# A change to a kernel

A Trainium2 kernel in Tile for eight cores. Each change is traced through the code before it is run; then its result is given, and at the end why.

## The inputs

From the reference program:

~~~python
kernel_name = 'mk_decoder_preln_d1_seqx_r4_526f86'
~~~

The reference program's inputs, by name, type and shape, before any split over the cores:

~~~text
x: bfloat16 [4, 512, 512]
ctx_2048: bfloat16 [4, 512, 512]
L0_attn_Wq: bfloat16 [512, 512]
L0_attn_Wk: bfloat16 [128, 512]
L0_attn_Wv: bfloat16 [128, 512]
L0_attn_Wo: bfloat16 [512, 512]
L0_ffn_w_gate: bfloat16 [2048, 512]
L0_ffn_w_up: bfloat16 [2048, 512]
L0_ffn_w_down: bfloat16 [512, 2048]
~~~

## The kernel

This version passes the check below.

~~~python
import numpy as np
from concourse import bass, mybir
from concourse.masks import make_identity
BF = mybir.dt.bfloat16
F32 = mybir.dt.float32
I8 = mybir.dt.int8
ACT = mybir.ActivationFunctionType
ALU = mybir.AluOpType
AX = mybir.AxisListType
MANUAL = {mybir.EngineType.PE}
GROUPS = [list(range(8))]
NEG = -1e30
MAGIC = 12582912.0
EPS = 1e-5
def input_shard_spec():
    c8 = ("core_a", "core_b", "hbm")
    return {
        "x": (("core_a", "core_b"), None, None),
        "ctx_2048": (("core_a", "core_b"), None, None),
        "L0_ffn_w_gate": (c8, None),
        "L0_ffn_w_up": (c8, None),
        "L0_ffn_w_down": (None, c8),
    }
def kernel(tc, ins, outs):
    nc = tc.nc
    out = outs[0]
    V, S, G, T_ = nc.vector, nc.scalar, nc.gpsimd, nc.tensor
    from contextlib import ExitStack
    with ExitStack() as es:
        cp = es.enter_context(tc.sbuf_pool(name="const", bufs=1))
        wk = es.enter_context(tc.sbuf_pool(name="work", bufs=2))
        w1 = es.enter_context(tc.sbuf_pool(name="work1", bufs=1))
        pp = es.enter_context(tc.sbuf_pool(name="probs", bufs=4))
        ps_x = es.enter_context(tc.psum_pool(name="ps_x", bufs=2))
        ps_s = es.enter_context(tc.psum_pool(name="ps_s", bufs=2))
        ps_o = es.enter_context(tc.psum_pool(name="ps_o", bufs=1))
        ps_m = es.enter_context(tc.psum_pool(name="ps_m", bufs=1))
        xn = cp.tile([128, 4, 512], BF, name="xn")
        for t in range(4):
            (nc.sync if t % 2 == 0 else nc.scalar).dma_start(
                out=xn[:, t], in_=ins["x"][0, t * 128:(t + 1) * 128, :])
        wnat = {}
        for n, q in (("L0_attn_Wq", nc.sync), ("L0_attn_Wk", nc.scalar), ("L0_attn_Wv", nc.scalar)):
            o = ins[n].shape[0]
            wnat[n] = cp.tile([128, o // 128, 512], BF, name=n)
            q.dma_start(out=wnat[n][:], in_=ins[n][:, :].rearrange("(t p) i -> p t i", p=128))
        fw = cp.tile([128, 3, 1024], BF, name="fw")
        nc.scalar.dma_start(out=fw[:, 0].rearrange("p (t i) -> p t i", t=2),
                            in_=ins["L0_ffn_w_gate"][:, :].rearrange("(t p) i -> p t i", p=128))
        nc.sync.dma_start(out=fw[:, 1].rearrange("p (t i) -> p t i", t=2),
                          in_=ins["L0_ffn_w_up"][:, :].rearrange("(t p) i -> p t i", p=128))
        nc.scalar.dma_start(out=fw[:, 2].rearrange("p (t i) -> p t i", t=4),
                            in_=ins["L0_ffn_w_down"][:, :].rearrange("(t p) i -> p t i", p=128))
        wo = cp.tile([128, 4, 512], BF, name="wo")
        nc.sync.dma_start(out=wo[:], in_=ins["L0_attn_Wo"][:, :].rearrange("(t p) i -> p t i", p=128))
        pid = nc.partition_id()
        par = pid % 2
        xo = cp.tile([128, 2, 512], BF, name="xo")
        co = cp.tile([128, 2, 512], BF, name="co")
        for dst, src in ((xo, ins["x"]), (co, ins["ctx_2048"])):
            v = src[0, :, :].rearrange("(t s w p) f -> s w p t f", t=2, s=2, w=2)
            for s in range(2):
                nc.sync.dma_start(out=dst[64 * s:64 * s + 64, :, :], in_=v[s, bass.ds(par, 1)])
        ident = cp.tile([128, 128], BF, name="ident")
        make_identity(nc, ident[:])
        nhalf = cp.tile([128, 4], F32, name="nhalf")
        G.memset(nhalf[:], -0.5)
        wqT = cp.tile([128, 4, 4, 8, 32], BF, name="wqT")
        V.memset(wqT[:].rearrange("p k j g d -> p (k j g d)").bitcast(F32), 0.0)
        wkT = cp.tile([128, 4, 8, 32], BF, name="wkT")
        V.memset(wkT[:].rearrange("p k g d -> p (k g d)").bitcast(F32), 0.0)
        ones = cp.tile([128, 128], F32, name="ones")
        V.memset(ones[:], 1.0)
        ones_b = cp.tile([128, 128], BF, name="ones_b")
        V.memset(ones_b[:], 1.0)
        d32 = cp.tile([128, 32], BF, name="d32")
        G.tensor_tensor(d32[:], ident[:, 0:32], ident[:, 32:64], ALU.add)
        G.tensor_tensor(d32[:], d32[:], ident[:, 64:96], ALU.add)
        G.tensor_tensor(d32[:], d32[:], ident[:, 96:128], ALU.add)
        big = cp.tile([128, 2, 192], BF, name="big")
        G.memset(big[:].rearrange("p a b -> p (a b)").bitcast(F32), 0.0)
        for i in range(4):
            v = big[32 * i:32 * i + 32]
            G.affine_select(out=v, in_=v, compare_op=ALU.is_ge, fill=NEG, base=64,
                            pattern=[[32, 2], [-1, 192]], channel_multiplier=1)
        def layernorm_stats(src, n, tag):
            st = wk.tile([128, n, 6], F32, name="st" + tag)
            mv = wk.tile([128, n, 2], F32, name="mv" + tag)
            rs = wk.tile([128, n], F32, name="rs" + tag)
            for t in range(n):
                V.bn_stats(st[:, t], src(t))
                V.bn_aggr(mv[:, t], st[:, t])
            G.tensor_scalar(rs[:], mv[:, :, 1], EPS, None, ALU.add)
            G.tensor_tensor(rs[:], rs[:], nhalf[:, 0:n], ALU.pow)
            return mv, rs
        xl = cp.tile([128, 4, 512], BF, name="xl")
        xlT = cp.tile([128, 4, 512], BF, name="xlT")
        bq = cp.tile([128, 192], BF, name="bq")
        mq = cp.tile([128, 512], BF, name="mq")
        e16 = cp.tile([1, 4, 32], BF, name="e16")
        onerow = cp.tile([1, 512], BF, name="onerow")
        mv, rs = layernorm_stats(lambda t: xn[:, t], 4, "a")
        sel = cp.tile([128, 2, 4, 64], BF, name="sel")
        G.memset(sel[:].rearrange("p a b c -> p (a b c)").bitcast(F32), 0.0)
        for rb in range(2):
            G.tensor_copy(sel[:, rb, :, 32 * rb:32 * rb + 32], d32[:].unsqueeze(1).to_broadcast([128, 4, 32]))
        mk = cp.tile([128, 2, 128], BF, name="mk")
        G.tensor_copy(mk[:], big[:, :, bass.ds(64 - par * 64, 128)])
        G.memset(e16[:], 0.0)
        G.memset(e16[:, :, 16:17], 1.0)
        G.memset(onerow[:], 1.0)
        mxh = [cp.tile([128, 2, 2, 2, 4, 32], BF, name="mxh%d" % T) for T in range(2)]
        for T in range(2):
            G.memset(mxh[T][:].rearrange("p a b c d e -> p (a b c d e)").bitcast(F32), 0.0)
        G.memset(bq[:].bitcast(F32), 0.0)
        for i in range(2):
            v = bq[64 * i:64 * i + 64]
            G.affine_select(out=v, in_=v, compare_op=ALU.is_ge, fill=NEG, base=64,
                            pattern=[[-1, 192]], channel_multiplier=1)
        G.memset(mq[:].bitcast(F32), 0.0)
        G.tensor_copy(mq[:, 384:512], bq[:, bass.ds(64 - par * 64, 128)])
        vp = cp.tile([128, 4, 8, 17], BF, name="vp")
        G.memset(vp[:, :, :, 16:17], 1.0)
        vT = cp.tile([128, 2, 4, 2, 65], BF, name="vT")
        G.memset(vT[:, :, :, :, 64:65], 1.0)
        for k in range(4):
            pt = ps_x.tile([128, 4, 128], BF, name="x")
            for ob in range(4):
                T_.transpose(pt[:, ob], wnat["L0_attn_Wq"][:, ob, k * 128:(k + 1) * 128], ident[:])
            S.copy(wqT[:, k, :, :, 0:16].rearrange("p j g d -> p g j d"),
                          pt[:].rearrange("p b (g j d) -> p (b g) j d", g=2, j=4))
        pt = ps_x.tile([128, 4, 128], BF, name="x")
        for k in range(4):
            T_.transpose(pt[:, k], wnat["L0_attn_Wk"][:, 0, k * 128:(k + 1) * 128], ident[:])
        S.copy(wkT[:, :, :, 0:16], pt[:].rearrange("p k (g d) -> p k g d", d=16))
        wvT = cp.tile([128, 4, 128], BF, name="wvT")
        pt = ps_x.tile([128, 4, 128], BF, name="x")
        for k in range(4):
            T_.transpose(pt[:, k], wnat["L0_attn_Wv"][:, 0, k * 128:(k + 1) * 128], ident[:])
        S.copy(wvT[:], pt[:])
        for t in range(4):
            V.tensor_scalar(xl[:, t], xn[:, t], mv[:, t, 0:1], rs[:, t:t + 1], ALU.subtract, ALU.mult)
            pt = ps_s.tile([128, 4, 128], BF, name="s")
            for k in range(4):
                T_.transpose(pt[:, k], xl[:, t, k * 128:(k + 1) * 128], ident[:])
            V.tensor_copy(xlT[:, :, t * 128:(t + 1) * 128], pt[:])
        qT = [cp.tile([128, 4, 4, 64], BF, name="qT%d" % s) for s in range(2)]
        kT = [cp.tile([128, 512], BF, name="kT%d" % s) for s in range(2)]
        own = xlT[:].rearrange("p k (t w q) -> p k t w q", t=4, w=2)
        def qk(s):
            pm = ps_m.tile([128, 512], F32, name="mm")
            for k in range(4):
                T_.matmul(pm[:], wkT[:, k, 4 * s:4 * s + 4, :], xlT[:, k, :], start=(k == 0), stop=False)
            T_.matmul(pm[:], e16[:].rearrange("p c d -> p (c d)"), onerow[:], start=False, stop=True)
            S.copy(kT[s][:], pm[:])
            yield
            pm = ps_s.tile([128, 4, 4, 64], F32, name="s")
            for jj in range(4):
                for k in range(4):
                    T_.matmul(pm[:, jj], wqT[:, k, jj, 4 * s:4 * s + 4, :], own[:, k, :, bass.ds(par, 1), :],
                              start=(k == 0), stop=(k == 3))
                if jj % 2:
                    (V.tensor_copy if jj == 1 else S.copy)(
                        qT[s][:, :, jj - 1:jj + 1, :].rearrange("p t j q -> p j t q"), pm[:, jj - 1:jj + 1])
                yield
        woT = cp.tile([128, 4, 512], BF, name="woT")
        def v_and_rest():
            pm = ps_m.tile([128, 4, 128], F32, name="mm")
            for t in range(4):
                for k in range(4):
                    T_.matmul(pm[:, t], xlT[:, k, t * 128:(t + 1) * 128], wvT[:, k], start=(k == 0), stop=(k == 3))
            S.copy(vp[:, :, :, 0:16], pm[:].rearrange("p t (g d) -> p t g d", d=16))
            yield
            for T in range(2):
                pt = ps_s.tile([128, 4, 128], BF, name="s")
                for nb in range(4):
                    T_.transpose(pt[:, nb], co[:, T, nb * 128:(nb + 1) * 128], ident[:])
                S.copy(vT[:, T, :, :, 0:64], pt[:].rearrange("p n (h c) -> p n h c", h=2))
                yield
            for k in range(4):
                pt = ps_s.tile([128, 4, 128], BF, name="s")
                for ob in range(4):
                    T_.transpose(pt[:, ob], wo[:, ob, k * 128:(k + 1) * 128], ident[:])
                S.copy(woT[:, k].rearrange("p (b o) -> p b o", b=4), pt[:])
                yield
        def max_pass(T, s, res):
            for t2 in range(2):
                t = 2 * T + t2
                W = (t + 1) * 128
                npk = 2 if t < 2 else 1
                for jp0 in range(0, 2, npk):
                    for c in range(4):
                        r = slice(32 * c, 32 * c + 32)
                        st = ps_x.tile([128, npk, W], F32, name="x")
                        for i in range(npk):
                            T_.matmul(st[:, i], qT[s][r, t, 2 * (jp0 + i):2 * (jp0 + i) + 2, :],
                                      kT[s][r, 0:W], start=True, stop=(T == 1))
                            for rb in range(2 if T == 0 else 0):
                                T_.matmul(st[:, i, W - 128:W], sel[r, rb, 0:2, :], mk[r, rb, :],
                                          start=False, stop=(rb == 1))
                        if T == 0:
                            V.tensor_reduce(mxh[T][:, s, t2, jp0:jp0 + npk, c, 16], st[:], axis=AX.X,
                                            op=ALU.max, negate=True)
                        else:
                            jk = wk.tile([128, 512], BF, name="jk")
                            V.tensor_tensor_reduce(jk[:, 0:W], st[:, 0], mq[:, 512 - W:512], -1.0, 3e38,
                                                   ALU.add, ALU.min, mxh[T][:, s, t2, jp0, c, 16:17])
                        yield
            q2 = wk.tile([128, 2, 4, 64], BF, name="q2_%d" % s)
            pt = ps_m.tile([128, 4, 128], BF, name="mm")
            for t2 in range(2):
                for jp in range(2):
                    T_.transpose(pt[:, t2 * 2 + jp], mxh[T][:, s, t2, jp].rearrange("p c d -> p (c d)"), ident[:])
            V.tensor_tensor(q2[:].rearrange("p t j q -> p (t j q)"), pt[:].rearrange("p a b -> p (a b)"),
                            qT[s][:, 2 * T:2 * T + 2].rearrange("p t j q -> p (t j q)"), ALU.add)
            res[s] = q2
            yield
        def exp_pass(T, s, res, on):
            q2 = res[s]
            ot = ps_o.tile([128, 4, 4, 17], F32, name="o")
            state = {"first": True}
            last = 2 * T + 1
            def pv(k, cs, pr):
                for i, c in enumerate(cs):
                    g = 4 * s + c
                    for j in range(4):
                        if k < last:
                            T_.matmul(ot[:, c, j, :], pr[:, i, j * 128:j * 128 + 128], vp[:, k, g, :],
                                      start=state["first"], stop=False, skip_group_check=True)
                        else:
                            T_.matmul(ot[64:128, c, j, :], pr[:, i, j * 64:j * 64 + 64], vp[:, k, g, :],
                                      start=False, stop=True, skip_group_check=True)
                        state["first"] = False
            pend = []
            for k in range(2 * T + 2):
                for c0 in range(0, 4, 2):
                    cs = (c0, c0 + 1)
                    rr = [slice(32 * c, 32 * c + 32) for c in cs]
                    ks = slice(k * 128, (k + 1) * 128)
                    st = ps_s.tile([128, 2, 512], F32, name="s")
                    pr = pp.tile([128, 2, 512], BF, name="p")
                    if k < last:
                        sv = st[:].rearrange("p i (j t q) -> p i j t q", j=4, t=2)
                        for i, r in enumerate(rr):
                            T_.matmul(sv[:, i], kT[s][r, ks], q2[r].rearrange("p t j q -> p j t q"),
                                      start=True, stop=(k < last - 1))
                        for rb in range(2 if k == last - 1 else 0):
                            for i, r in enumerate(rr):
                                T_.matmul(sv[:, i, :, 0, :], mk[r, rb, :], sel[r, rb], start=False, stop=(rb == 1))
                        S.activation(pr[:], st[:], ACT.Exp, scale=0.25)
                    else:
                        for i, r in enumerate(rr):
                            T_.matmul(st[:, i, 0:256], kT[s][r, ks], q2[r, 1], start=True, stop=False)
                        for rb in range(2):
                            for i, r in enumerate(rr):
                                T_.matmul(st[:, i, 0:256], mk[r, rb, :], sel[r, rb], start=False, stop=(rb == 1))
                        S.activation(pr[:, :, 0:256], st[:, :, 0:256], ACT.Exp, scale=0.25)
                    pend.append((k, cs, pr))
                    yield
                    if len(pend) > 2:
                        pv(*pend.pop(0))
                        yield
            while pend:
                pv(*pend.pop(0))
                yield
            ov = ot[:].rearrange("p c j d -> p (c j) d")
            rr = wk.tile([128, 16], F32, name="rr")
            V.reciprocal(rr[:], ov[:, :, 16])
            V.tensor_tensor(on[:, s * 256:(s + 1) * 256].rearrange("p (a d) -> p a d", d=16), ov[:, :, 0:16],
                            rr[:].unsqueeze(2).to_broadcast([128, 16, 16]), ALU.mult)
            yield
        x3 = cp.tile([128, 2, 512], F32, name="x3")
        def cross(T, on):
            pt = ps_m.tile([128, 4, 128], BF, name="mm")
            for k in range(4):
                T_.transpose(pt[:, k], on[:, k * 128:(k + 1) * 128], ident[:])
            oT = wk.tile([128, 4, 128], BF, name="oT")
            S.copy(oT[:], pt[:])
            yield
            pm = ps_m.tile([128, 512], F32, name="mm")
            for k in range(4):
                T_.matmul(pm[:], oT[:, k], woT[:, k], start=(k == 0), stop=(k == 3))
            x2 = wk.tile([128, 512], F32, name="x2")
            V.tensor_tensor(x2[:], pm[:], xo[:, T], ALU.add)
            mv, rs = layernorm_stats(lambda _: x2[:], 1, "b")
            qx = wk.tile([128, 512], BF, name="qx")
            V.tensor_scalar(qx[:], x2[:], mv[:, 0, 0:1], rs[:, 0:1], ALU.subtract, ALU.mult)
            yield
            yield
            yield
            rs2 = [slice(0, 64), slice(64, 128)]
            nm = wk.tile([128, 2, 4], F32, name="nm")
            dg = w1.tile([128, 2, 4, 128], BF, name="dg")
            for mb in range(4):
                sts = [ps_x.tile([128, 512], F32, name="x") for _ in range(2)]
                for hh in range(2):
                    T_.matmul(sts[hh][:], qx[rs2[hh], mb * 128:(mb + 1) * 128], co[rs2[hh], T, :], start=True, stop=True)
                for hh in range(2):
                    V.tensor_reduce(nm[:, hh, mb:mb + 1], sts[hh][:], axis=AX.X, op=ALU.max, negate=True)
                    V.tensor_scalar(dg[:, hh, mb], ident[:], nm[:, hh, mb:mb + 1], None, ALU.mult)
                yield
            prs = []
            for nb in range(4):
                st = ps_s.tile([128, 2, 512], F32, name="s")
                pr = pp.tile([128, 2, 512], BF, name="p")
                for hh in range(2):
                    T_.matmul(st[:, hh], co[rs2[hh], T, nb * 128:(nb + 1) * 128], qx[rs2[hh], :], start=True, stop=False)
                for hh in range(2):
                    T_.matmul(st[:, hh], ones_b[:], dg[:, hh], start=False, stop=True)
                S.activation(pr[:], st[:], ACT.Exp, scale=0.125)
                prs.append(pr)
                yield
            rn = wk.tile([128, 4, 2, 64], BF, name="rn")
            for hh in range(2):
                ot = ps_o.tile([128, 4, 65], F32, name="o")
                for mb in range(4):
                    for nb in range(4):
                        T_.matmul(ot[:, mb], prs[nb][:, hh, mb * 128:mb * 128 + 128], vT[:, T, nb, hh],
                                  start=(nb == 0), stop=(nb == 3))
                rx = wk.tile([128, 4], F32, name="rx")
                V.reciprocal(rx[:], ot[:, :, 64])
                V.tensor_tensor(rn[:, :, hh], ot[:, :, 0:64], rx[:].unsqueeze(2).to_broadcast([128, 4, 64]), ALU.mult)
                yield
            pt = ps_m.tile([128, 4, 128], BF, name="mm")
            for mb in range(4):
                T_.transpose(pt[:, mb], rn[:, mb].rearrange("p h c -> p (h c)"), ident[:])
            V.tensor_tensor(x3[:, T], x2[:], pt[:].rearrange("p a b -> p (a b)"), ALU.add)
            yield
        wq_all = cp.tile([128, 3, 8, 1024], BF, name="wq_all")
        wq_mine = cp.tile([128, 3, 1024], BF, name="wq_mine")
        fwT = cp.tile([128, 3, 1024], BF, name="fwT")
        asum = cp.tile([128, 4], F32, name="asum")
        G.memset(asum[:], 0.0)
        tot_all = cp.tile([128, 8, 4], F32, name="tot_all")
        wsc = cp.tile([128, 4], F32, name="wsc")
        thr = cp.tile([128, 2, 4], F32, name="thr")
        def w_sum():
            junk = w1.tile([128, 1024], BF, name="junk")
            for m in range(3):
                S.activation(junk[:], fw[:, m], ACT.Abs, accum_out=asum[:, m:m + 1])
            pm = ps_m.tile([128, 4], F32, name="mm")
            T_.matmul(pm[:], ones[:], asum[:], start=True, stop=True)
            tot = cp.tile([128, 4], F32, name="tot")
            V.tensor_copy(tot[:], pm[:])
            with tc.collective(replica_groups=GROUPS, shared_outs=[tot_all[:]], sems=1, stream="tot") as cc:
                (recv,) = cc.sems
                inc = cc.remote_dma_broadcast_einops(tot_all[:], tot[:], remote_sem=recv, repeat="R p f -> S p R f")
                cc.wait_inc(recv, inc, acquire=[tot_all[:]])
            yield
        def w_transpose():
            for m in range(3):
                if m < 2:
                    pt = ps_s.tile([128, 4, 2, 128], BF, name="s")
                    for k in range(4):
                        for ob in range(2):
                            T_.transpose(pt[:, k, ob], fw[:, m, ob * 512 + k * 128:ob * 512 + (k + 1) * 128], ident[:])
                else:
                    pt = ps_s.tile([128, 2, 4, 128], BF, name="s")
                    for ii in range(2):
                        for ob in range(4):
                            T_.transpose(pt[:, ii, ob], fw[:, m, ob * 256 + ii * 128:ob * 256 + (ii + 1) * 128], ident[:])
                S.copy(fwT[:, m], pt[:].rearrange("p a b c -> p (a b c)"))
                yield
        def w_ternary():
            V.tensor_reduce(wsc[:], tot_all[:].rearrange("p r f -> p f r"), axis=AX.X, op=ALU.add)
            V.tensor_scalar(wsc[:], wsc[:], 1.0 / 1048576.0, EPS, ALU.mult, ALU.add)
            V.tensor_scalar(thr[:, 0], wsc[:], 0.5, None, ALU.mult)
            V.tensor_scalar(thr[:, 1], wsc[:], -0.5, None, ALU.mult)
            for m in range(3):
                neg = w1.tile([128, 1024], BF, name="neg")
                V.tensor_scalar(neg[:], fwT[:, m], thr[:, 1, m:m + 1], None, ALU.is_lt)
                V.tensor_scalar(wq_mine[:, m], fwT[:, m], thr[:, 0, m:m + 1], None, ALU.is_gt)
                V.tensor_tensor(wq_mine[:, m], wq_mine[:, m], neg[:], ALU.subtract)
                with tc.collective(replica_groups=GROUPS, shared_outs=[wq_all[:, m]], sems=1, stream="w%d" % m) as cc:
                    (recv,) = cc.sems
                    inc = cc.remote_dma_broadcast_einops(wq_all[:, m], wq_mine[:, m], remote_sem=recv,
                                                         repeat="R p f -> S p R f")
                    cc.wait_inc(recv, inc, acquire=[wq_all[:, m]])
                yield
        def ffn(T):
            mv, rs = layernorm_stats(lambda _: x3[:, T], 1, "c")
            xl3 = w1.tile([128, 512], F32, name="xl3")
            V.tensor_scalar(xl3[:], x3[:, T], mv[:, 0, 0:1], rs[:, 0:1], ALU.subtract, ALU.mult)
            sc = wk.tile([128, 8], F32, name="sc")
            V.tensor_reduce(sc[:, 0:1], xl3[:], axis=AX.X, op=ALU.max, apply_absolute_value=True)
            V.tensor_scalar(sc[:, 1:2], sc[:, 0:1], 1.0 / 127.0, EPS, ALU.mult, ALU.add)
            V.reciprocal(sc[:, 2:3], sc[:, 1:2])
            xq8 = wk.tile([128, 512], I8, name="xq8")
            xq = wk.tile([128, 512], BF, name="xq")
            V.tensor_scalar(xq8[:], xl3[:], sc[:, 2:3], None, ALU.mult)
            V.tensor_copy(xq[:], xq8[:])
            V.tensor_scalar(sc[:, 3:4], sc[:, 1:2], wsc[:, 0:1], 0.5, ALU.mult, ALU.mult)
            V.scalar_tensor_tensor(sc[:, 4:5], sc[:, 1:2], wsc[:, 1:2], sc[:, 3:4], ALU.mult, ALU.mult)
            yield
            pt = ps_m.tile([128, 4, 128], BF, name="mm")
            for k in range(4):
                T_.transpose(pt[:, k], xq[:, k * 128:(k + 1) * 128], ident[:])
            xqT = wk.tile([128, 4, 128], BF, name="xqT")
            S.copy(xqT[:], pt[:])
            h = wk.tile([128, 4, 512], BF, name="h")
            am = wk.tile([128, 4], F32, name="am")
            for oc in range(4):
                gu = []
                st2 = ps_s.tile([128, 2, 512], F32, name="s")
                for m in range(2):
                    st = st2[:, m]
                    w = wq_all[:, m].rearrange("p r (k o) -> p k r o", k=4)
                    for k in range(4):
                        T_.matmul(st, xqT[:, k], w[:, k, 2 * oc:2 * oc + 2, :], start=(k == 0), stop=(k == 3))
                    gu.append(st)
                th = w1.tile([128, 512], F32, name="th")
                S.activation(th[:], gu[0], ACT.Tanh, scale=sc[:, 3:4])
                a = wk.tile([128, 512], F32, name="a")
                V.scalar_tensor_tensor(a[:], th[:], 1.0, gu[0], ALU.add, ALU.mult)
                V.scalar_tensor_tensor(h[:, oc], a[:], sc[:, 4:5], gu[1], ALU.mult, ALU.mult)
                V.tensor_reduce(am[:, oc:oc + 1], h[:, oc], axis=AX.X, op=ALU.max, apply_absolute_value=True)
                yield
            V.tensor_reduce(sc[:, 5:6], am[:], axis=AX.X, op=ALU.max)
            V.tensor_scalar(sc[:, 6:7], sc[:, 5:6], 1.0 / 127.0, EPS, ALU.mult, ALU.add)
            V.reciprocal(sc[:, 7:8], sc[:, 6:7])
            dsc = wk.tile([128, 1], F32, name="dsc")
            V.tensor_scalar(dsc[:], sc[:, 6:7], wsc[:, 2:3], None, ALU.mult)
            hqT = wk.tile([128, 16, 128], BF, name="hqT")
            pm = ps_o.tile([128, 512], F32, name="o")
            for oc in range(5):
                if oc < 4:
                    h8 = wk.tile([128, 512], I8, name="h8")
                    hq = wk.tile([128, 512], BF, name="hq")
                    V.tensor_scalar(h8[:], h[:, oc], sc[:, 7:8], None, ALU.mult)
                    (G if oc % 2 else V).tensor_copy(hq[:], h8[:])
                    pt = ps_x.tile([128, 4, 128], BF, name="x")
                    for k in range(4):
                        T_.transpose(pt[:, k], hq[:, k * 128:(k + 1) * 128], ident[:])
                    S.copy(hqT[:, oc * 4:oc * 4 + 4], pt[:])
                if oc > 0:
                    for i in range(oc * 4 - 4, oc * 4):
                        T_.matmul(pm[:], hqT[:, i], wq_all[:, 2, i // 2, (i % 2) * 512:(i % 2) * 512 + 512],
                                  start=(i == 0), stop=(i == 15))
                yield
            y = wk.tile([128, 512], BF, name="y")
            V.scalar_tensor_tensor(y[:], pm[:], dsc[:], x3[:, T], ALU.mult, ALU.add)
            ya = w1.tile([128, 8, 512], BF, name="ya")
            with tc.collective(replica_groups=GROUPS, shared_outs=[ya[:]], sems=1, stream="y%d" % T) as cc:
                (recv,) = cc.sems
                inc = cc.remote_dma_broadcast_einops(ya[:], y[:], remote_sem=recv, repeat="R p f -> S p R f")
                cc.wait_inc(recv, inc, acquire=[ya[:]])
            ov = out[:, :, :].rearrange("b (t s w p) f -> t s p b w f", t=2, s=2, w=2)
            yv = ya[:].rearrange("p (b w) f -> p b w f", w=2)
            for s in range(2):
                for w in range(2):
                    (nc.sync if s == 0 else nc.scalar).dma_start(out=ov[T, s][:, :, w, :],
                                                                 in_=yv[64 * s:64 * s + 64, :, w, :])
            yield
        def run(*streams):
            while True:
                for i, (g, n) in enumerate(streams):
                    for _ in range(n):
                        try:
                            next(g)
                        except StopIteration:
                            if i == 0:
                                return
                            break
        def seq(*gens):
            for g in gens:
                yield from g
        on = [wk.tile([128, 512], BF, name="on") for _ in range(2)]
        q2a, q2b = {}, {}
        with tc.manual_schedule(engines=MANUAL):
            pro = seq(qk(0), qk(1), v_and_rest(), w_sum(), w_transpose())
            for _ in range(5):
                next(pro)
            run((seq(max_pass(0, 0, q2a)), 2), (pro, 2))
            m01 = max_pass(0, 1, q2a)
            for _ in pro:
                next(m01, None)
            e00 = exp_pass(0, 0, q2a, on[0])
            run((m01, 1), (e00, 1))
            m10 = max_pass(1, 0, q2b)
            run((e00, 1), (m10, 1))
            run((exp_pass(0, 1, q2a, on[0]), 1), (m10, 1))
            wt = w_ternary()
            run((wt, 1), (m10, 1))
            run((m10, 1))
            x0 = cross(0, on[0])
            m11 = max_pass(1, 1, q2b)
            e10 = exp_pass(1, 0, q2b, on[1])
            run((m11, 1), (e10, 1))
            run((e10, 1), (x0, 1))
            run((exp_pass(1, 1, q2b, on[1]), 2), (x0, 1))
            f0 = ffn(0)
            x1 = cross(1, on[1])
            run((x0, 1))
            run((x1, 1), (f0, 1))
            run((f0, 1))
            run((ffn(1), 1))
~~~

## The check

Each version is built for the chip and then run in the instruction-level simulator with its race detector on. The run must end, and the outputs must be finite and agree with the reference within bounds. A version can fail by a data race, a semaphore race, a deadlock, NaN or inf, wrong values, a read of memory that it has not written, or a refusal by the build. The simulator fills memory that was never written with NaN and refuses most reads of bytes that still belong to an earlier tile. Tile gives a tile its slot at its first write; tiles of one tag take their slots in the order in which the code first writes them, while other ready work may be reordered; a deadlock over slots is found when the kernel is built.

## Change 1, to the kernel above

~~~diff
--- before.py
+++ after.py
@@ -73,16 +73,10 @@
         V.memset(ones[:], 1.0)
         ones_b = cp.tile([128, 128], BF, name="ones_b")
         V.memset(ones_b[:], 1.0)
-        d32 = cp.tile([128, 32], BF, name="d32")
-        G.tensor_tensor(d32[:], ident[:, 0:32], ident[:, 32:64], ALU.add)
-        G.tensor_tensor(d32[:], d32[:], ident[:, 64:96], ALU.add)
-        G.tensor_tensor(d32[:], d32[:], ident[:, 96:128], ALU.add)
-        big = cp.tile([128, 2, 192], BF, name="big")
-        G.memset(big[:].rearrange("p a b -> p (a b)").bitcast(F32), 0.0)
-        for i in range(4):
-            v = big[32 * i:32 * i + 32]
-            G.affine_select(out=v, in_=v, compare_op=ALU.is_ge, fill=NEG, base=64,
-                            pattern=[[32, 2], [-1, 192]], channel_multiplier=1)
+        cm = cp.tile([128, 4], F32, name="cm")
+        G.memset(cm[:], 0.0)
+        for c in range(4):
+            G.memset(cm[32 * c:32 * c + 32, c:c + 1], 1.0)
         def layernorm_stats(src, n, tag):
             st = wk.tile([128, n, 6], F32, name="st" + tag)
             mv = wk.tile([128, n, 2], F32, name="mv" + tag)
@@ -93,25 +87,19 @@
             G.tensor_scalar(rs[:], mv[:, :, 1], EPS, None, ALU.add)
             G.tensor_tensor(rs[:], rs[:], nhalf[:, 0:n], ALU.pow)
             return mv, rs
-        xl = cp.tile([128, 4, 512], BF, name="xl")
+        xl = xn
         xlT = cp.tile([128, 4, 512], BF, name="xlT")
-        bq = cp.tile([128, 192], BF, name="bq")
-        mq = cp.tile([128, 512], BF, name="mq")
         e16 = cp.tile([1, 4, 32], BF, name="e16")
         onerow = cp.tile([1, 512], BF, name="onerow")
         mv, rs = layernorm_stats(lambda t: xn[:, t], 4, "a")
-        sel = cp.tile([128, 2, 4, 64], BF, name="sel")
-        G.memset(sel[:].rearrange("p a b c -> p (a b c)").bitcast(F32), 0.0)
-        for rb in range(2):
-            G.tensor_copy(sel[:, rb, :, 32 * rb:32 * rb + 32], d32[:].unsqueeze(1).to_broadcast([128, 4, 32]))
-        mk = cp.tile([128, 2, 128], BF, name="mk")
-        G.tensor_copy(mk[:], big[:, :, bass.ds(64 - par * 64, 128)])
         G.memset(e16[:], 0.0)
         G.memset(e16[:, :, 16:17], 1.0)
         G.memset(onerow[:], 1.0)
         mxh = [cp.tile([128, 2, 2, 2, 4, 32], BF, name="mxh%d" % T) for T in range(2)]
         for T in range(2):
             G.memset(mxh[T][:].rearrange("p a b c d e -> p (a b c d e)").bitcast(F32), 0.0)
+        bq = cp.tile([128, 192], BF, name="bq")
+        mq = cp.tile([128, 512], BF, name="mq")
         G.memset(bq[:].bitcast(F32), 0.0)
         for i in range(2):
             v = bq[64 * i:64 * i + 64]
@@ -119,6 +107,9 @@
                             pattern=[[-1, 192]], channel_multiplier=1)
         G.memset(mq[:].bitcast(F32), 0.0)
         G.tensor_copy(mq[:, 384:512], bq[:, bass.ds(64 - par * 64, 128)])
+        mk = mq[:, 384:512]
+        sel = cp.tile([128, 4, 64], BF, name="sel")
+        G.tensor_copy(sel[:], ident[:, 0:64].unsqueeze(1).to_broadcast([128, 4, 64]))
         vp = cp.tile([128, 4, 8, 17], BF, name="vp")
         G.memset(vp[:, :, :, 16:17], 1.0)
         vT = cp.tile([128, 2, 4, 2, 65], BF, name="vT")
@@ -145,14 +136,18 @@
                 T_.transpose(pt[:, k], xl[:, t, k * 128:(k + 1) * 128], ident[:])
             V.tensor_copy(xlT[:, :, t * 128:(t + 1) * 128], pt[:])
         qT = [cp.tile([128, 4, 4, 64], BF, name="qT%d" % s) for s in range(2)]
-        kT = [cp.tile([128, 512], BF, name="kT%d" % s) for s in range(2)]
+        kT = [cp.tile([128, 4, 512], BF, name="kT%d" % s) for s in range(2)]
         own = xlT[:].rearrange("p k (t w q) -> p k t w q", t=4, w=2)
         def qk(s):
             pm = ps_m.tile([128, 512], F32, name="mm")
             for k in range(4):
                 T_.matmul(pm[:], wkT[:, k, 4 * s:4 * s + 4, :], xlT[:, k, :], start=(k == 0), stop=False)
             T_.matmul(pm[:], e16[:].rearrange("p c d -> p (c d)"), onerow[:], start=False, stop=True)
-            S.copy(kT[s][:], pm[:])
+            for c in range(4):
+                if c % 2:
+                    V.tensor_scalar(kT[s][:, c], pm[:], cm[:, c:c + 1], None, ALU.mult)
+                else:
+                    S.activation(kT[s][:, c], pm[:], ACT.Copy, scale=cm[:, c:c + 1])
             yield
             pm = ps_s.tile([128, 4, 4, 64], F32, name="s")
             for jj in range(4):
@@ -190,14 +185,12 @@
                 npk = 2 if t < 2 else 1
                 for jp0 in range(0, 2, npk):
                     for c in range(4):
-                        r = slice(32 * c, 32 * c + 32)
                         st = ps_x.tile([128, npk, W], F32, name="x")
                         for i in range(npk):
-                            T_.matmul(st[:, i], qT[s][r, t, 2 * (jp0 + i):2 * (jp0 + i) + 2, :],
-                                      kT[s][r, 0:W], start=True, stop=(T == 1))
-                            for rb in range(2 if T == 0 else 0):
-                                T_.matmul(st[:, i, W - 128:W], sel[r, rb, 0:2, :], mk[r, rb, :],
-                                          start=False, stop=(rb == 1))
+                            T_.matmul(st[:, i], qT[s][:, t, 2 * (jp0 + i):2 * (jp0 + i) + 2, :],
+                                      kT[s][:, c, 0:W], start=True, stop=(T == 1))
+                            if T == 0:
+                                T_.matmul(st[:, i, W - 128:W], sel[:, 0:2, :], mk, start=False, stop=True)
                         if T == 0:
                             V.tensor_reduce(mxh[T][:, s, t2, jp0:jp0 + npk, c, 16], st[:], axis=AX.X,
                                             op=ALU.max, negate=True)
@@ -235,25 +228,22 @@
             for k in range(2 * T + 2):
                 for c0 in range(0, 4, 2):
                     cs = (c0, c0 + 1)
-                    rr = [slice(32 * c, 32 * c + 32) for c in cs]
                     ks = slice(k * 128, (k + 1) * 128)
                     st = ps_s.tile([128, 2, 512], F32, name="s")
                     pr = pp.tile([128, 2, 512], BF, name="p")
                     if k < last:
                         sv = st[:].rearrange("p i (j t q) -> p i j t q", j=4, t=2)
-                        for i, r in enumerate(rr):
-                            T_.matmul(sv[:, i], kT[s][r, ks], q2[r].rearrange("p t j q -> p j t q"),
+                        for i, c in enumerate(cs):
+                            T_.matmul(sv[:, i], kT[s][:, c, ks], q2[:].rearrange("p t j q -> p j t q"),
                                       start=True, stop=(k < last - 1))
-                        for rb in range(2 if k == last - 1 else 0):
-                            for i, r in enumerate(rr):
-                                T_.matmul(sv[:, i, :, 0, :], mk[r, rb, :], sel[r, rb], start=False, stop=(rb == 1))
+                        for i in range(2 if k == last - 1 else 0):
+                            T_.matmul(sv[:, i, :, 0, :], mk, sel[:], start=False, stop=True)
                         S.activation(pr[:], st[:], ACT.Exp, scale=0.25)
                     else:
-                        for i, r in enumerate(rr):
-                            T_.matmul(st[:, i, 0:256], kT[s][r, ks], q2[r, 1], start=True, stop=False)
-                        for rb in range(2):
-                            for i, r in enumerate(rr):
-                                T_.matmul(st[:, i, 0:256], mk[r, rb, :], sel[r, rb], start=False, stop=(rb == 1))
+                        for i, c in enumerate(cs):
+                            T_.matmul(st[:, i, 0:256], kT[s][:, c, ks], q2[:, 1], start=True, stop=False)
+                        for i in range(2):
+                            T_.matmul(st[:, i, 0:256], mk, sel[:], start=False, stop=True)
                         S.activation(pr[:, :, 0:256], st[:, :, 0:256], ACT.Exp, scale=0.25)
                     pend.append((k, cs, pr))
                     yield
@@ -327,7 +317,6 @@
             V.tensor_tensor(x3[:, T], x2[:], pt[:].rearrange("p a b -> p (a b)"), ALU.add)
             yield
         wq_all = cp.tile([128, 3, 8, 1024], BF, name="wq_all")
-        wq_mine = cp.tile([128, 3, 1024], BF, name="wq_mine")
         fwT = cp.tile([128, 3, 1024], BF, name="fwT")
         asum = cp.tile([128, 4], F32, name="asum")
         G.memset(asum[:], 0.0)
@@ -368,12 +357,13 @@
             V.tensor_scalar(thr[:, 1], wsc[:], -0.5, None, ALU.mult)
             for m in range(3):
                 neg = w1.tile([128, 1024], BF, name="neg")
+                pos = w1.tile([128, 1024], BF, name="pos")
                 V.tensor_scalar(neg[:], fwT[:, m], thr[:, 1, m:m + 1], None, ALU.is_lt)
-                V.tensor_scalar(wq_mine[:, m], fwT[:, m], thr[:, 0, m:m + 1], None, ALU.is_gt)
-                V.tensor_tensor(wq_mine[:, m], wq_mine[:, m], neg[:], ALU.subtract)
+                V.tensor_scalar(pos[:], fwT[:, m], thr[:, 0, m:m + 1], None, ALU.is_gt)
+                V.tensor_tensor(fwT[:, m], pos[:], neg[:], ALU.subtract)
                 with tc.collective(replica_groups=GROUPS, shared_outs=[wq_all[:, m]], sems=1, stream="w%d" % m) as cc:
                     (recv,) = cc.sems
-                    inc = cc.remote_dma_broadcast_einops(wq_all[:, m], wq_mine[:, m], remote_sem=recv,
+                    inc = cc.remote_dma_broadcast_einops(wq_all[:, m], fwT[:, m], remote_sem=recv,
                                                          repeat="R p f -> S p R f")
                     cc.wait_inc(recv, inc, acquire=[wq_all[:, m]])
                 yield
@@ -467,30 +457,30 @@
         on = [wk.tile([128, 512], BF, name="on") for _ in range(2)]
         q2a, q2b = {}, {}
         with tc.manual_schedule(engines=MANUAL):
-            pro = seq(qk(0), qk(1), v_and_rest(), w_sum(), w_transpose())
-            for _ in range(5):
+            for _ in seq(qk(0), w_sum()):
+                pass
+            m00, m01 = max_pass(0, 0, q2a), max_pass(0, 1, q2a)
+            pro = seq(qk(1), v_and_rest(), w_transpose())
+            run((m00, 2), (pro, 1))
+            for _ in range(2):
                 next(pro)
-            run((seq(max_pass(0, 0, q2a)), 2), (pro, 2))
-            m01 = max_pass(0, 1, q2a)
-            for _ in pro:
-                next(m01, None)
             e00 = exp_pass(0, 0, q2a, on[0])
-            run((m01, 1), (e00, 1))
+            run((m01, 1), (e00, 1), (pro, 1))
             m10 = max_pass(1, 0, q2b)
-            run((e00, 1), (m10, 1))
-            run((exp_pass(0, 1, q2a, on[0]), 1), (m10, 1))
+            run((e00, 1), (m10, 1), (pro, 1))
+            run((pro, 1), (m10, 1))
             wt = w_ternary()
-            run((wt, 1), (m10, 1))
-            run((m10, 1))
-            x0 = cross(0, on[0])
+            run((exp_pass(0, 1, q2a, on[0]), 1), (m10, 1), (wt, 1))
+            run((m10, 1), (wt, 1))
+            run((wt, 1))
+            x0, x1 = cross(0, on[0]), cross(1, on[1])
+            f0, f1 = ffn(0), ffn(1)
             m11 = max_pass(1, 1, q2b)
             e10 = exp_pass(1, 0, q2b, on[1])
             run((m11, 1), (e10, 1))
             run((e10, 1), (x0, 1))
-            run((exp_pass(1, 1, q2b, on[1]), 2), (x0, 1))
-            f0 = ffn(0)
-            x1 = cross(1, on[1])
-            run((x0, 1))
+            run((exp_pass(1, 1, q2b, on[1]), 1), (x0, 1))
+            run((x0, 1), (x1, 1))
             run((x1, 1), (f0, 1))
             run((f0, 1))
-            run((ffn(1), 1))
+            run((f1, 1))
~~~

### Trace

1. The diff, hunk by hunk.
 - `d32` and `big` go; `cm` [128,4] F32 arrives, with a 1.0 block for each 32 partitions.
 - `xl = xn` makes the normalisation run in place. The old `sel` and `mk` go, and `bq`, `mq` move down.
 - `mk = mq[:, 384:512]`; `sel` becomes [128,4,64], copied from `ident[:, 0:64]`.
 - `kT[s]` becomes [128,4,512], one masked copy per c, made by ScalarE or VectorE from PSUM tag "mm".
 - `max_pass` and `exp_pass` contract over 128 partitions instead of 32, with one mask matmul in place of two.
 - `wq_mine` goes; `pos` is new in `w1`; the ternary weights overwrite `fwT[:, m]`, which is then broadcast.
 - The schedule changes: `w_sum` is early, `pro` is shorter, `wt` is interleaved, and `exp_pass(1, 1)` runs 1:1 with `x0` instead of 2:1.

2. Mask values. `bq` keeps 0 where 64 + p - i >= 0, with p local to each 64 partitions. With par = 0 the slice starts at 64, so column y is allowed when y <= p. With par = 1 it starts at 0, so y <= 64 + p. `sel[p, j, q]` is 1 only at p = q < 64, and rows 64 to 127 are zero. Hence `sel[:, 0:2, :]` against `mk` gives `mk[q, y]` in 128 rows, and `mk` against `sel[:]` gives the transpose in 256 columns. The fill is finite, so zero times -1e30 is zero. The masks are right.

3. Does a contraction over 128 rows mix heads? `kT[s][:, c]` is `pm` times `cm[:, c:c+1]`, so rows outside 32c to 32c+31 are zero. Row 16 of the block keeps the 1 from `e16`, which meets the negated maximum in `q2`. Other rows of `q2` are finite and meet zeros. `cm` is written by GpSimd in quadrant-sized pieces before `qk` reads it, and a [128,1] fp32 pointer scale is an ordinary operand on both engines. The values hold.

4. In place: `V.tensor_scalar(xl[:, t], xn[:, t], ...)` has exactly equal input and output ranges. The `bn_stats` reads of `xn` are traced earlier, and `xo` loads `ins["x"]` on its own. Nothing else reads raw `xn`.

5. Ternary: `neg` and `pos` both read `fwT[:, m]` before `V.tensor_tensor(fwT[:, m], pos[:], neg[:], ALU.subtract)`, and the broadcast is traced after it. `w_transpose` must be finished by then: `run((pro, 1), (m10, 1))` exhausts `pro` before `wt` is made. `tot_all` comes from `w_sum`, run first.

6. Early schedule. `pro` yields 5 (`qk(1)`), 7 and 3. `m00` yields 8 + 1 = 9, so `run((m00, 2), (pro, 1))` gives `pro` four steps, and two further nexts make six. At step 5 `qT[1]` is complete, and at step 6 `vp` is written, ahead of `e00` and `m01`. The "s" tile that `qk(1)` holds over four steps meets only "x" and "mm" users. PSUM is 2 + 4 + 1 + 1 = 8 banks, as before.

7. Late schedule. Under T = 1, `max_pass` yields 2·2·4 + 1 = 17 and `exp_pass` yields 8 scores + 8 `pv` + 1 = 17. In `run((m11, 1), (e10, 1))` both reach 17. The following `run((e10, 1), (x0, 1))` meets StopIteration at its first next and returns, so `x0` has advanced by zero.

8. `cross` yields: 1 (`oT`), 2 to 4 (`qx` and blanks), 5 to 8 (`mb`), 9 to 12 (`prs`), 13 and 14 (`hh`), 15. Previously, with exp at 2 per trip, its 17 steps allowed `x0` only 8 steps, so `prs` and the "o" tile came after `exp_pass(1, 1)` had finished. At 1:1, `x0` reaches step n right after exp step n. Do they now hold the same slots?

9. Tag "o", `ps_o` with `bufs=1`. The exp steps run: 1, 2, 3 scores A0 to A2; 4 pv0; 5 A3; 6 pv1; 7 A4; 8 pv2; 9 A5; 10 pv3; 11 A6; 12 pv4; 13 A7; 14 pv5; 15 pv6; 16 pv7; 17 the reciprocal and scaling. Its `ot` is first written at step 4 and last read at step 17. `x0` step 13 executes `ot = ps_o.tile([128, 4, 65], F32, name="o")` and its first matmul writes it. That is after exp step 13 and before 14. `MANUAL` names the PE, so TensorE keeps the traced order. The cross matmul needs the slot, the slot needs pv5 to pv7 and step 17, and those matmuls stand behind it on the PE. That is a cycle.

10. Tags "p" (4 slots) and "s" (2 slots) close a cycle even sooner. After exp step 9, A3, A4, A5 are live and C0 (`x0` step 9) takes the fourth "p" slot; pv3 frees one for C1. A6 at step 11 must wait for pv4 at step 12, which can run. C2's exp then needs a slot while A5, A6, C0, C1 are live, and only pv5 at step 14 frees one. C2 and C3 score tiles fill both "s" slots, so A7's score matmul at step 13 blocks the PE before pv5.

11. Could other work release these? C0 and C1 are freed only by `x0` steps 13 and 14, later still on the PE. Reordering on ScalarE or VectorE does not move a PE matmul, and each waiter's predecessor lies later in the fixed PE order.

12. What follows is not worse: `run((x0, 1), (x1, 1))` would return at once, and `x1` against `f0` keeps its old interleaving, with `f0` ended after 11 steps, before `x1` step 13.

13. Weighing: masks, masked keys, in-place normalisation and weight reuse hold. The 1:1 interleave of `exp_pass(1, 1)` with `x0` puts a second "o" tile inside the lifetime of the first in a one-slot pool, and exhausts "p" and "s" as well. This is certain under the manual PE order and should surface as a slot deadlock when the kernel is built.

Verdict before the run: it deadlocks (chance of passing: 4 in 100).

### Result

The version deadlocked.

~~~text
concourse.bass_interp.DeadlockException: Deadlock detected!
Tile ya_1672 (needed by I-1674, InstRemoteDMABroadcastHostgenTriggerAnt from kernel.py::433) is waiting for a slot of tag 'ya' (without tag= or offset=, a tile's tag is its name) of pool 'work1' (bufs=1); all of that tag's slots are held by ya_1455.
Tile p_1122 (needed by I-1127, InstActivation from kernel.py::300) is waiting for a slot of tag 'p' (without tag= or offset=, a tile's tag is its name) of pool 'probs' (bufs=4); all of that tag's slots are held by p_1086, p_1093, p_1108, p_1115.
Tile s_1143 (needed by I-1145, InstMatmult from kernel.py::244) is waiting for a slot of tag 's' (without tag= or offset=, a tile's tag is its name) of pool 'ps_s' (bufs=2); all of that tag's slots are held by s_1121, s_1136.
If the tiles on a line above must be live at the same time, raise bufs= for their tag or give some of them another tag.
Core 0, ins I-1142, InstActivation from kernel.py::300 deadlocked waiting for instruction I-1127, InstActivation from kernel.py::300 to start in instruction I-1142
Core 0, ins I-1146, InstMatmult from kernel.py::244 deadlocked waiting for instruction I-1145, InstMatmult from kernel.py::244 to start in instruction I-1146
Core 0, ins I-1147, InstMatmult from kernel.py::246 deadlocked waiting for instruction I-1145, InstMatmult from kernel.py::244 to start in instruction I-1147
Core 0, ins I-1147, InstMatmult from kernel.py::246 deadlocked waiting for instruction I-1146, InstMatmult from kernel.py::244 to start in instruction I-1147
Core 0, ins I-1148, InstMatmult from kernel.py::246 deadlocked waiting for instruction I-1147, InstMatmult from kernel.py::246 to start in instruction I-1148
Core 0, ins I-1149, InstActivation from kernel.py::247 deadlocked waiting for instruction I-1148, InstMatmult from kernel.py::246 to complete in instruction I-1149
[cut]
~~~

## Trying a fix

Steps 9 and 10 found this: `p_1122` is C2, shut out by A5, C0, C1 and A6 (`p_1086` to `p_1115`); `s_1143` is A7, shut out by C2 and C3 (`s_1121`, `s_1136`). The exp pass must again finish before the ninth step of `x0`.

~~~diff
--- before.py
+++ after.py
@@ -480,5 +480,5 @@
             run((m11, 1), (e10, 1))
             run((e10, 1), (x0, 1))
-            run((exp_pass(1, 1, q2b, on[1]), 1), (x0, 1))
+            run((exp_pass(1, 1, q2b, on[1]), 2), (x0, 1))
             run((x0, 1), (x1, 1))
             run((x1, 1), (f0, 1))
~~~

Two exp steps per trip leave `x0` at step 8, before its first "p", "s" or "o" tile. The new risk is that `run((x0, 1), (x1, 1))` now really interleaves: `x1` makes 7 steps and writes `dg` only after `x0` step 13. Then `f0` reaches its "o" tile at step 7, after `x1` step 14 has finished its own. No cycle over slots shows in this order, and the values were already traced as right, so a pass is likely. Chance of passing: 88 in 100.

The patched version passed the check.

The pass confirms that the old 2:1 ratio removes the cycles over slots; the patched version was not run on a chip. It cures the fault and gives up only the change's overlap of `exp_pass(1, 1)` with later `cross` steps. Before the run, "must again finish" was too strong: more "p" slots, with the cross "o" tiles placed elsewhere, might also mend it. No run tested the other hunks alone.

## Why change 1 failed

The rule that decides comes from the code and the message: `MANUAL` fixes the PE order, and a tile waits for its slot until its tag has one free. A matmul that frees a slot therefore has to stand ahead of any PE instruction that waits for that slot, even through another tag. Here pv5, which would free the "p" slot of A5, stands behind the score matmul of A7. That matmul waits for the "s" slot of C2 or C3, and the exp of C2 waits for a "p" slot. Before the change the 2:1 ratio kept `x0` at step 8, before any `prs`.

The `ya` line of the message concerns a tag that only `ffn` uses. The patch leaves `ffn` and that pool as they are and passes, so this wait is not a fault of its own.

On a chip. The build stops while the instructions are being ordered, so no program exists and nothing reaches a chip.

The trace in hindsight. Step 10 decided the case, and the yield counts of steps 7 and 8 hold as written.

Step 13 names the "o" tile first, though step 10 already calls the "p" and "s" cycle sooner. The printed message lists no "o" wait; that second cycle of step 9 lies behind A7 in the PE order and was not reached. The restored ratio removes it too, since the "o" tile of `x0` again comes after the exp pass has finished.

Step 12 holds for the failing version. In the patched version `run((x0, 1), (x1, 1))` no longer returns at once: `x1` makes seven steps beside the last seven of `x0`, and `f0` then starts beside `x1` step 8.

The failing build stopped before the masks, the masked keys, the in-place normalisation and the `fwT` reuse could run. The patched version carries all four unchanged, so its pass bears out steps 2 to 5.

To carry over. When a change alters how generators that share pool tags are interleaved under a manual PE order, list the live tiles of each tag step by step and check that the matmul freeing a slot comes before the PE instruction that waits for it, directly or through another tag.
